# A change to a kernel

A Trainium2 kernel in Tile for eight cores. Each change is traced through the code before it is run; then its result is given, and at the end why.

## The inputs

From the reference program:

~~~python
kernel_name = 'mk_adaln_ffn_d1_seqx_r8_b09360'
~~~

The reference program's inputs, by name, type and shape, before any split over the cores:

~~~text
x: bfloat16 [4, 256, 256]
cond_1024: bfloat16 [4, 128]
L0_cond_W3: bfloat16 [128, 256]
L0_cond_b3: bfloat16 [256]
L0_cond_W2: bfloat16 [256, 256]
L0_cond_b2: bfloat16 [256]
L0_ffn_ln_w: bfloat16 [256]
L0_ffn_ff_ln_w: bfloat16 [256]
L0_ffn_wq: bfloat16 [256, 2048]
L0_ffn_wk: bfloat16 [256, 512]
L0_ffn_wv: bfloat16 [256, 512]
L0_ffn_wo: bfloat16 [2048, 256]
L0_ffn_wg: bfloat16 [256, 16]
L0_ffn_w1: bfloat16 [16, 256, 256]
L0_ffn_w3: bfloat16 [16, 256, 256]
L0_ffn_w2: bfloat16 [16, 256, 256]
~~~

## The kernel

This version passes the check below.

~~~python
from contextlib import ExitStack
import ml_dtypes
import numpy as np
import concourse.bass as bass
import concourse.tile as tile
from concourse import mybir
F32 = mybir.dt.float32
BF = mybir.dt.bfloat16
ACT = mybir.ActivationFunctionType
ALU = mybir.AluOpType
AX = mybir.AxisListType
NEG = -1.0e30
PAD = -3.0e38
EPS = 1e-05
def input_shard_spec():
    ab = ("core_a", "core_b")
    return {"x": (ab, None, None), "cond_1024": (ab, None)}
def _tokens(par):
    own, oth = np.arange(128) * 2 + par, np.arange(128) * 2 + 1 - par
    return own, np.concatenate([oth[0:64], own[0:64], oth[64:128], own[64:128]])
def _mask(par):
    own, tok = _tokens(par)
    return np.where(tok[None, 0:128] <= own[0:64, None], 0.0, NEG).astype(np.float32)
def _const_core():
    half = 32
    inv = (1.0 / 150000.0 ** (np.arange(half, dtype=np.float32) / np.float32(half))).astype(np.float32)
    ang = np.arange(256, dtype=np.float32)[:, None] * inv[None, :]
    cos, sin = np.cos(ang).astype(np.float32), np.sin(ang).astype(np.float32)
    tab = np.concatenate([cos, cos, -sin, sin], 1)
    res = []
    for par in range(2):
        own, tok = _tokens(par)
        res.append(np.concatenate([tab[tok[0:128]], tab[tok[128:256]], tab[own] / 8.0, np.tile(_mask(par), (2, 1))], 1))
    return np.concatenate(res, 0).astype(ml_dtypes.bfloat16)
def _const_pick():
    res = np.zeros((4, 32, 2, 128), np.float32)
    for c in range(2):
        res[:, c, c] = 1.0
    return res.reshape(128, 256).astype(ml_dtypes.bfloat16)
def kernel(tc: tile.TileContext, ins: dict, outs: list) -> None:
    nc = tc.nc
    out = outs[0]
    x = ins["x"]
    cc_dram = nc.inline_tensor(_const_core(), name="cc_tab")
    pk_dram = nc.inline_tensor(_const_pick(), name="pk_tab")
    with ExitStack() as es:
        cp = es.enter_context(tc.sbuf_pool(name="cp", bufs=1))
        wp = es.enter_context(tc.sbuf_pool(name="wp", bufs=2))
        ps = es.enter_context(tc.psum_pool(name="ps", bufs=1))
        turn = [0]
        def bank(tag, shape, dt=F32, n=None):
            if n is None:
                n = turn[0]
                turn[0] += 1
            else:
                n += base
            return ps.tile(shape, dt, name="t_" + tag, tag=f"bank{n % 8}", bufs=1)
        def row(key):
            return ins[key][:].rearrange("(o n) -> o n", o=1)
        rows = cp.tile([1, 5, 256], BF, name="rows")
        w3c = cp.tile([128, 256], BF, name="w3c")
        x_sb = cp.tile([128, 2, 256], BF, name="x_sb")
        w2c = cp.tile([128, 2, 256], BF, name="w2c")
        condT = cp.tile([128, 1], BF, name="condT")
        nc.sync.dma_start(x_sb[:], x[0, :, :].rearrange("(t p) n -> p t n", p=128))
        nc.sync.dma_start(condT[:], ins["cond_1024"][:, :].rearrange("o p -> p o"))
        nc.sync.dma_start(w3c[:], ins["L0_cond_W3"][:, :])
        nc.sync.dma_start(w2c[:], ins["L0_cond_W2"][:, :].rearrange("(k p) n -> p k n", p=128))
        cols = cp.tile([128, 2, 2, 1], BF, name="cols")
        def load_col(j, key):
            nc.sync.dma_start(cols[:, j], ins[key][:].rearrange("(k p o) -> p k o", p=128, o=1))
        load_col(0, "L0_cond_b2")
        wk = cp.tile([128, 2, 512], BF, name="wk")
        nc.sync.dma_start(wk[:], ins["L0_ffn_wk"][:, :].rearrange("(k p) n -> p k n", p=128))
        load_col(1, "L0_ffn_ln_w")
        wq = [cp.tile([128, 2, 512], BF, name=f"wq{b}") for b in range(4)]
        wqv = ins["L0_ffn_wq"][:, :].rearrange("(k p) (b n) -> b p k n", p=128, b=4)
        for b in range(2):
            nc.sync.dma_start(wq[b][:], wqv[b])
        nc.sync.dma_start(rows[:, 2, :], row("L0_cond_b2"))
        wv = cp.tile([128, 2, 512], BF, name="wv")
        nc.sync.dma_start(wv[:], ins["L0_ffn_wv"][:, :].rearrange("(k p) n -> p k n", p=128))
        for b in range(2, 4):
            nc.sync.dma_start(wq[b][:], wqv[b])
        nc.sync.dma_start(rows[:, 4, :], row("L0_ffn_ff_ln_w"))
        wg = cp.tile([128, 2, 16], BF, name="wg")
        nc.sync.dma_start(wg[:], ins["L0_ffn_wg"][:, :].rearrange("(k p) n -> p k n", p=128))
        wo = cp.tile([128, 16, 256], BF, name="wo")
        nc.sync.dma_start(wo[:], ins["L0_ffn_wo"][:, :].rearrange("(k p) n -> p k n", p=128))
        wm = {}
        for q in range(4):
            for key in ("w1", "w3", "w2"):
                wm[key, q] = cp.tile([128, 4, 2, 256], BF, name=f"{key}_{q}")
                for k in range(2):
                    nc.sync.dma_start(
                        wm[key, q][:, :, k, :],
                        ins["L0_ffn_" + key][4 * q : 4 * q + 4, 128 * k : 128 * k + 128, :].rearrange("e p n -> p e n"),
                    )
        es.enter_context(tc.manual_schedule(engines={mybir.EngineType.PE, mybir.EngineType.Activation, mybir.EngineType.DVE, mybir.EngineType.Pool}))
        ones = cp.tile([128, 128], BF, name="ones")
        nc.vector.memset(ones[:], 1.0)
        nc.scalar.preload_act_table_set("natural_log_exp_and_others")
        epsc = cp.tile([128, 1], F32, name="epsc")
        nc.vector.memset(epsc[:], EPS)
        frac = cp.tile([128, 1], BF, name="frac")
        nc.vector.memset(frac[:], 1.0 / 256.0)
        apar = nc.scalar.partition_id() % 2
        ident = cp.tile([128, 128], BF, name="ident")
        nc.gpsimd.dma_start(rows[:, 1, :], row("L0_cond_b3"))
        nc.gpsimd.memset(ident[:], 0.0)
        nc.gpsimd.affine_select(ident[:], ident[:], pattern=[[-1, 128]], compare_op=ALU.not_equal, fill=1.0, base=0, channel_multiplier=1)
        gpar = nc.gpsimd.partition_id() % 2
        cc = cp.tile([128, 512], BF, name="cc")
        nc.gpsimd.dma_start(cc[:], cc_dram[bass.ds(gpar * 128, 128), :])
        picks = cp.tile([128, 2, 128], BF, name="picks")
        nc.gpsimd.dma_start(picks[:].rearrange("p h k -> p (h k)"), pk_dram[:, :])
        shift = cp.tile([128, 128], BF, name="shift")
        nc.gpsimd.memset(shift[:], 0.0)
        nc.gpsimd.affine_select(shift[:], shift[:], pattern=[[-1, 128]], compare_op=ALU.not_equal, fill=1.0, base=-64, channel_multiplier=1)
        nident = cp.tile([128, 128], BF, name="nident")
        nc.gpsimd.memset(nident[:], 0.0)
        nc.gpsimd.affine_select(nident[:], nident[:], pattern=[[-1, 128]], compare_op=ALU.not_equal, fill=-1.0, base=0, channel_multiplier=1)
        x_own = cp.tile([128, 256], BF, name="x_own")
        nc.gpsimd.dma_start(x_own[:, None, :], x[0, :, :].rearrange("(p two) n -> p two n", two=2)[:, bass.ds(gpar, 1), :])
        rhs = [cp.tile([128, 192], BF, name=f"rhs{j}") for j in range(2)]
        mx = [cp.tile([128, 2, 2, 32], BF, name=f"mx{j}") for j in range(2)]
        for j in range(2):
            nc.vector.memset(mx[j][:], 0.0)
        v_sb = cp.tile([128, 2, 8, 64], BF, name="v_sb")
        lg = cp.tile([128, 32], F32, name="lg")
        nc.vector.memset(lg[:], PAD)
        t8 = cp.tile([128, 8], F32, name="t8")
        nc.vector.memset(t8[:], PAD)
        one1 = ones[0:1, 0:1]
        near = cc[:, 384:512]
        def keep_warm(n, w=4, b=None):
            pw = bank("b", [128, w, 128], n=b)
            for _ in range(n):
                nc.tensor.matmul(pw[:], lhsT=ones[:], rhs=ones[:, None, :].broadcast_to([128, w, 128]), start=True, stop=True)
        keep_warm(4)
        keep_warm(1, 2)
        pxt = bank("a", [128, 2, 256], BF)
        for t in range(2):
            for k in range(2):
                nc.tensor.transpose(pxt[:, k, 128 * t : 128 * t + 128], x_sb[:, t, 128 * k : 128 * k + 128], ident[:])
        xT = cp.tile([128, 2, 256], BF, name="xT")
        pxv = pxt[:].rearrange("p k (q two) -> p k two q", two=2)
        nc.scalar.copy(xT[:, :, None, 64:192], pxv[:, :, bass.ds(apar, 1), :])
        nc.scalar.copy(
            xT[:].rearrange("p k (r i) -> p k r i", r=4)[:, :, 0:4:3, :],
            pxv[:, :, bass.ds(apar * (-1) + 1, 1), :].rearrange("p k two (r i) -> p k (two r) i", r=2),
        )
        pvs = bank("a", [128, 2])
        for k in range(2):
            for t in range(2):
                nc.tensor.matmul(pvs[:, k : k + 1], lhsT=x_sb[:, t, 128 * k : 128 * k + 128], rhs=frac[:], start=(t == 0), stop=(t == 1))
        keep_warm(1, 1)
        pq = bank("o", [128, 2])
        for k in range(2):
            nc.tensor.matmul(pq[:, k : k + 1], lhsT=w3c[:, 128 * k : 128 * k + 128], rhs=condT[:], start=True, stop=False)
            nc.tensor.matmul(pq[:, k : k + 1], lhsT=rows[:, 1, 128 * k : 128 * k + 128], rhs=one1, start=False, stop=True)
        qe = cp.tile([128, 2], F32, name="qe")
        nc.vector.tensor_scalar(qe[:], pq[:], 0.0, 256.0, ALU.max, ALU.mult)
        keep_warm(5, 1)
        w2s = cp.tile([128, 2, 256], BF, name="w2s")
        s2 = cp.tile([128, 2], BF, name="s2")
        nc.vector.tensor_tensor(s2[:], pvs[:], qe[:], ALU.mult)
        for k in range(2):
            nc.vector.tensor_scalar(w2s[:, k, :], w2c[:, k, :], qe[:, k : k + 1], None, ALU.mult)
        cT = cp.tile([128, 2, 256], BF, name="cT")
        hT = cp.tile([128, 2, 256], BF, name="hT")
        sq = cp.tile([128, 2, 256], BF, name="sq")
        pct = [bank("a", [128, 256]) for _ in range(2)]
        def c_mm(m):
            for k in range(2):
                nc.tensor.matmul(pct[m][:], lhsT=w2s[:, k, 128 * m : 128 * m + 128], rhs=xT[:, k, :], start=(k == 0), stop=(k == 1))
        pbs = bank("o", [128, 2])
        for m in range(2):
            for k in range(2):
                nc.tensor.matmul(pbs[:, m : m + 1], lhsT=w2c[:, k, 128 * m : 128 * m + 128], rhs=s2[:, k : k + 1], start=(k == 0), stop=(k == 1))
        bcol = cp.tile([128, 2], F32, name="bcol")
        nc.vector.tensor_tensor(bcol[:], pbs[:], cols[:, 0, :, 0], ALU.add)
        lncol = cp.tile([128, 2], F32, name="lncol")
        nc.vector.tensor_copy(lncol[:], cols[:, 1, :, 0])
        keep_warm(1, 1)
        c_mm(0)
        c_mm(1)
        pco = bank("a", [128, 256])
        for k in range(2):
            nc.tensor.matmul(pco[:], lhsT=xT[:, k, 64:192], rhs=w2s[:, k, :], start=(k == 0), stop=False)
            nc.tensor.matmul(pco[:], lhsT=s2[:, k : k + 1].broadcast_to([128, 128]), rhs=w2c[:, k, :], start=False, stop=False)
        nc.scalar.activation(cT[:, 0, :], pct[0][:], ACT.Relu, bias=bcol[:, 0:1])
        nc.vector.tensor_scalar(cT[:, 1, :], pct[1][:], bcol[:, 1:2], 0.0, ALU.add, ALU.max)
        nc.scalar.activation(hT[:, 0, :], cT[:, 0, :], ACT.Copy, scale=lncol[:, 0:1])
        nc.vector.tensor_scalar(hT[:, 1, :], cT[:, 1, :], lncol[:, 1:2], None, ALU.mult)
        nc.scalar.activation(sq[:, 0, :], cT[:, 0, :], ACT.Square)
        nc.vector.tensor_tensor(sq[:, 1, :], cT[:, 1, :], cT[:, 1, :], ALU.mult)
        hTo = hT[:, :, 64:192]
        q_sb = [cp.tile([128, 4, 128], BF, name=f"q_sb{b}") for b in range(4)]
        qf = [cp.tile([128, 8, 64], BF, name=f"qf{b}") for b in range(4)]
        qr = [cp.tile([128, 8, 64], BF, name=f"qr{b}") for b in range(4)]
        def key_tile(t):
            return [(slice(0, 128), slice(0, 128))] if t == 0 else [(slice(0, 64), slice(192, 256)), (slice(64, 128), slice(128, 192))]
        def keyed(w, t):
            pt = bank("b", [128, 8, 64])
            for k in range(2):
                for rows_o, cols in key_tile(t):
                    nc.tensor.matmul(pt[rows_o], lhsT=hT[:, k, cols], rhs=w[:, k, :], start=(k == 0), stop=(k == 1))
            return pt
        pk = [keyed(wk, 0)]
        pss = bank("o", [128, 3])
        for t in range(3):
            for rows_o, cols in key_tile(t) if t < 2 else [(slice(0, 128), slice(64, 192))]:
                for k in range(2):
                    nc.tensor.matmul(pss[rows_o, t : t + 1], lhsT=sq[:, k, cols], rhs=ones[:, 0:1], start=(k == 0), stop=(k == 1))
        kb = cp.tile([128, 2, 8, 64], BF, name="kb")
        nc.vector.tensor_copy(kb[:, 0], pk[0][:])
        lms = cp.tile([128, 3], F32, name="lms")
        nc.scalar.activation(lms[:], pss[:], ACT.Ln, bias=epsc[:], scale=1.0 / 256.0)
        rinv = cp.tile([128, 3], F32, name="rinv")
        nc.scalar.activation(rinv[:], lms[:], ACT.Exp, scale=-0.5)
        def proj_mms(b):
            pqh = bank("a", [128, 8, 64])
            for k in range(2):
                nc.tensor.matmul(pqh[:], lhsT=hTo[:, k, :], rhs=wq[b][:, k, :], start=(k == 0), stop=(k == 1))
            return pqh
        def proj_out(b, pqh):
            nc.scalar.copy(qf[b][:], pqh[:])
        def proj(b):
            proj_out(b, proj_mms(b))
        proj(0)
        pk.append(keyed(wk, 1))
        nc.tensor.matmul(pco[:], lhsT=ones[0:1, 0:128], rhs=rows[:, 2, :], start=False, stop=True)
        nc.scalar.copy(kb[:, 1], pk[1][:])
        tab = cp.tile([128, 3, 2, 64], BF, name="tab")
        for t in (2, 0, 1):
            nc.vector.tensor_scalar(tab[:, t].rearrange("p c d -> p (c d)"), cc[:, 128 * t : 128 * t + 128], rinv[:, t : t + 1], None, ALU.mult)
        kk = cp.tile([128, 2, 8, 64], BF, name="kk")
        kT = [cp.tile([128, 2, 256], BF, name=f"kT{b}") for b in range(4)]
        def rope_k(g0, n, parts=(0, 1), e2=nc.vector):
            gs = slice(g0, g0 + n)
            if 1 not in parts:
                kcu[g0] = [wp.tile([128, 2, n, 64], BF, name=f"{nm}_{g0}", bufs=1) for nm in ("kc", "ku")]
            elif 0 in parts:
                kcu[g0] = [wp.tile([128, 2, n, 64], BF, name=nm) for nm in ("kc", "ku")]
            kc, ku = kcu[g0]
            if 0 in parts:
                nc.vector.tensor_tensor(kc[:], kb[:, :, gs, :], tab[:, 0:2, None, 0, :].broadcast_to([128, 2, n, 64]), ALU.mult)
                for ts in (slice(0, 1), slice(1, 2)) if e2 is nc.gpsimd else (slice(0, 2),):
                    for lo, hi in ((0, 32), (32, 0)):
                        sin = tab[:, ts, None, 1, lo : lo + 32].broadcast_to([128, ts.stop - ts.start, n, 32])
                        e2.tensor_tensor(ku[:, ts, :, lo : lo + 32], kb[:, ts, gs, hi : hi + 32], sin, ALU.mult)
            if 1 in parts:
                nc.vector.tensor_tensor(kk[:, :, gs, :], kc[:], ku[:], ALU.add)
        kcu = {}
        def trans_k(b, copy=nc.scalar.copy, n=None):
            pkt = bank("o", [128, 2, 256], BF, n)
            for j in range(2):
                for t in range(2):
                    for i in range(2):
                        nc.tensor.transpose(pkt[64 * i : 64 * i + 64, j, 128 * t : 128 * t + 128], kk[:, t, 2 * b + j, :], ident[:])
            copy(kT[b][:], pkt[:])
        pT = {}
        oT = [cp.tile([128, 4, 128], BF, name=f"oT{b}") for b in range(4)]
        def rope_q(b, fast, parts=(0, 1, 2), qc=None, qu=None):
            e = nc.vector if fast else nc.gpsimd
            if 0 in parts:
                qc = wp.tile([128, 8, 64], BF, name="qc")
                e.tensor_tensor(qc[:], qf[b][:], tab[:, 2, None, 0, :].broadcast_to([128, 8, 64]), ALU.mult)
            if 1 in parts:
                qu = wp.tile([128, 8, 64], BF, name="qu")
                e.tensor_tensor(qu[:, :, 0:32], qf[b][:, :, 32:64], tab[:, 2, None, 1, 0:32].broadcast_to([128, 8, 32]), ALU.mult)
                e.tensor_tensor(qu[:, :, 32:64], qf[b][:, :, 0:32], tab[:, 2, None, 1, 32:64].broadcast_to([128, 8, 32]), ALU.mult)
            if 2 in parts:
                e.tensor_tensor(qr[b][:], qc[:], qu[:], ALU.add)
            return qu if parts == (1,) else qc
        def trans_q_mms(b, n=None):
            pqt = bank("o", [128, 4, 128], BF, n)
            for c in range(4):
                nc.tensor.transpose(pqt[:, c, :], qr[b][:, 2 * c : 2 * c + 2, :], ident[:])
            return pqt
        def trans_q(b, n=None):
            nc.scalar.copy(q_sb[b][:], trans_q_mms(b, n)[:])
        def halves(i):
            return slice(64 * i, 64 * i + 64)
        def scores_near(b, n0=None, n1=None):
            p1 = [bank("a", [128, 4, 128], n=n) for n in (n0, n1)]
            for i, pick in ((0, ident), (1, shift)):
                nc.tensor.matmul(p1[i][:], lhsT=pick[halves(i), :], rhs=near[halves(i), None, :].broadcast_to([64, 4, 128]), start=True, stop=False)
            for c in range(4):
                for i in range(2):
                    nc.tensor.matmul(p1[i][:, c, :], lhsT=q_sb[b][halves(i), c, :], rhs=kT[b][halves(i), c // 2, 0:128], start=False, stop=(c == 3))
            m = mx[b % 2]
            for i in range(2):
                nc.vector.tensor_reduce(m[:, :, i, 0:2], p1[i][:].rearrange("p (g c) k -> p g c k", c=2), axis=AX.X, op=ALU.max)
        def scores_far(b, n=None):
            m = mx[b % 2]
            m1 = wp.tile([128, 4], BF, name="m1")
            m1s = wp.tile([128, 4], BF, name="m1s")
            p1b = bank("a", [128, 4, 128], n=n)
            if True:
                nc.tensor.matmul(p1b[:], lhsT=ident[:], rhs=near[:, None, :].broadcast_to([128, 4, 128]), start=True, stop=False)
            for c in range(4):
                for i in range(2):
                    nc.tensor.matmul(p1b[halves(i), c, :], lhsT=q_sb[b][halves(i), c, 64:128], rhs=kT[b][halves(i), c // 2, 128:256], start=False, stop=(c == 3))
            far = p1b
            nc.vector.tensor_reduce(m1[:], far[:], axis=AX.X, op=ALU.max)
            nc.vector.tensor_copy(m1s[64:128, :], m1[0:64, :])
            for i, far_max in ((1, m1), (0, m1s)):
                nc.vector.tensor_tensor(m[64:128, :, i, 0:2], m[64:128, :, i, 0:2], far_max[64:128, :].rearrange("p (g c) -> p g c", c=2), ALU.max)
        def trans_max(b, n):
            pm = bank("o", [128, 192], n=n)
            flat = mx[b % 2][:].rearrange("p g i c -> p (g i c)")
            nc.tensor.matmul(pm[:, 0:128], lhsT=flat, rhs=nident[:], start=True, stop=True)
            nc.tensor.matmul(pm[:, 128:192], lhsT=flat, rhs=nident[:, 64:128], start=True, stop=True)
            nc.vector.tensor_copy(rhs[b % 2][:], pm[:])
        p2s = {}
        def exps_main(b, g):
            if g == 0:
                p2s[b] = [[bank("b", [128, 2, 192], n=2 * gg + i) for i in range(2)] for gg in range(2)]
            p2 = p2s[b][g]
            cs = slice(2 * g, 2 * g + 2)
            for i in range(2):
                nc.tensor.matmul(p2[i][:, :, 0:128], lhsT=kT[b][halves(i), g, 0:128], rhs=q_sb[b][halves(i), cs, :], start=True, stop=False)
            for i in range(2):
                nc.tensor.matmul(p2[i][:, :, 128:192], lhsT=kT[b][halves(i), g, 128:256], rhs=q_sb[b][halves(i), cs, 64:128], start=False, stop=False)
            for i in range(2):
                nc.tensor.matmul(
                    p2[i][:].rearrange("p c (r q) -> p c r q", q=64)[:, :, 0:3:2, :],
                    lhsT=near[halves(i), :],
                    rhs=ident[halves(i), None, None, halves(i)].broadcast_to([64, 2, 2, 64]),
                    start=False,
                    stop=False,
                )
        def exps(b):
            pT[b] = wp.tile([128, 2, 2, 2, 192], BF, name="pT")
            for c in range(2):
                for j in range(4):
                    rows_j = slice(32 * j, 32 * j + 32)
                    nc.tensor.matmul(p2s[b][j // 2][j % 2][:, c, :], lhsT=picks[rows_j, c, :], rhs=rhs[b % 2][rows_j, :], start=False, stop=(c == 1), tile_position=(32 * j, 0))
            for g in range(2):
                for i in range(2):
                    nc.scalar.activation(pT[b][:, g, i], p2s[b][g][i][:], ACT.Exp)
        def values(b, n0, n1, g0=0, n=2):
            pr = bank("o", [128, 2 * n, 128], n=n0)
            po = bank("o", [128, 2 * n, 128], n=n1)
            for g in range(g0, g0 + n):
                cs = slice(2 * (g - g0), 2 * (g - g0) + 2)
                for dst, lhs in ((pr, lambda far: ones[:, 0:64]), (po, lambda far: v_sb[:, far, 2 * b + g, :])):
                    for far in range(2):
                        ks = slice(128 * far, 128 + 64 * far)
                        for i in range(2):
                            nc.tensor.matmul(dst[halves(i), cs, 64 * far : 128], lhsT=lhs(far), rhs=pT[b][:, g, i, :, ks], start=(g == g0 and far == 0), stop=(g == g0 + n - 1 and far == 1))
            return oT[b][:, 2 * g0 : 2 * g0 + 2 * n, :], po, pr
        def inverted(*sums):
            logs = []
            for dst, po, pr in sums:
                logs.append(wp.tile(list(pr.shape), F32, name="ln_s"))
                nc.scalar.activation(logs[-1][:], pr[:], ACT.Ln)
            out_s = []
            for (dst, po, pr), ln_s in zip(sums, logs):
                rb = wp.tile(list(pr.shape), BF, name="rb")
                nc.scalar.activation(rb[:], ln_s[:], ACT.Exp, scale=-1.0)
                out_s.append((dst, po, rb))
            return out_s
        def scaled(dst, po, rb):
            nc.vector.tensor_tensor(dst, po[:], rb[:], ALU.mult)
        def wo_sum(b, cs):
            for c in cs:
                nc.tensor.matmul(px2[:], lhsT=oT[b][:, c, :], rhs=wo[:, 4 * b + c, :], start=False, stop=(b == 3 and c == 3))
        def load_v_mms(t):
            return keyed(wv, t)
        def load_v_out(t, pv):
            nc.scalar.activation(v_sb[:, t], pv[:], ACT.Copy, scale=rinv[:, t : t + 1])
        qc0 = rope_q(0, True, (0,))
        qu0 = rope_q(0, True, (1,))
        rope_k(0, 2, (0,), nc.gpsimd)
        rope_q(0, True, (2,), qc0, qu0)
        rope_k(0, 2, (1,), nc.gpsimd)
        proj(1)
        rope_q(1, False)
        c_own = cp.tile([128, 256], F32, name="c_own")
        nc.scalar.activation(c_own[:], pco[:], ACT.Relu)
        load_v_mm = [load_v_mms(0)]
        pj2 = proj_mms(2)
        trans_q(0)
        rope_k(2, 2, (0,))
        trans_k(0, nc.vector.tensor_copy)
        rope_k(2, 2, (1,))
        load_v_out(0, load_v_mm[0])
        proj_out(2, pj2)
        rope_q(2, False)
        rope_k(4, 4, (0,))
        proj(3)
        rope_q(3, False)
        scores_near(0)
        scores_far(0)
        c_hi = cp.tile([128, 256], BF, name="c_hi")
        c_lo = cp.tile([128, 256], BF, name="c_lo")
        nc.gpsimd.tensor_copy(c_hi[:], c_own[:])
        nc.gpsimd.tensor_tensor(c_lo[:], c_own[:], c_hi[:], ALU.subtract)
        trans_k(1)
        load_v_out(1, load_v_mms(1))
        trans_q(1)
        rope_k(4, 4, (1,))
        base = turn[0]
        res = None
        for g in range(2):
            exps_main(0, g)
        for b in range(4):
            trans_max(b, (4, 5, 4, 4)[b])
            if res:
                scaled(*res)
            if b < 3:
                scores_near(b + 1, *((5, 6), (6, 7), (5, 6))[b])
            else:
                px2 = bank("a", [128, 256], n=7)
                nc.tensor.matmul(px2[:], lhsT=ident[:], rhs=c_hi[:], start=True, stop=False)
                nc.tensor.matmul(px2[:], lhsT=ident[:], rhs=c_lo[:], start=False, stop=False)
                wo_sum(0, range(4))
            exps(b)
            if b < 3:
                scores_far(b + 1, (7, 5, 4)[b])
            if b == 0:
                trans_k(2, n=4)
            if b == 1:
                trans_q(3, 4)
            if b == 2:
                pf = bank("a", [128, 256], n=7)
                nc.tensor.matmul(pf[:], lhsT=ones[0:1, 0:128], rhs=rows[:, 4, :], start=True, stop=True)
                ffw = cp.tile([128, 256], BF, name="ffw")
                nc.scalar.copy(ffw[:], pf[:])
            if b < 3:
                exps_main(b + 1, 0)
            if b == 0:
                trans_k(3, nc.vector.tensor_copy, 5)
                trans_q(2, 6)
            if b < 3:
                (res,) = inverted(values(b, *((7, 4), (6, 7), (5, 6))[b]))
                exps_main(b + 1, 1)
        wo_sum(1, range(2))
        res = inverted(*[values(3, *((5, 4), (0, 1))[g], g, 1) for g in range(2)])
        wo_sum(1, range(2, 4))
        wo_sum(2, range(4))
        for g in range(2):
            scaled(*res[g])
            wo_sum(3, range(2 * g, 2 * g + 2))
        keep_warm(2, 4, 2)
        h2 = cp.tile([128, 256], BF, name="h2")
        nc.vector.tensor_tensor(h2[:], px2[:], ffw[:], ALU.mult)
        junk = cp.tile([128, 256], BF, name="junk")
        ss2 = cp.tile([128, 1], F32, name="ss2")
        nc.scalar.activation(junk[:], px2[:], ACT.Square, accum_out=ss2[:])
        lms2 = cp.tile([128, 1], F32, name="lms2")
        nc.scalar.activation(lms2[:], ss2[:], ACT.Ln, bias=epsc[:], scale=1.0 / 256.0)
        ri2 = cp.tile([128, 1], F32, name="ri2")
        nc.scalar.activation(ri2[:], lms2[:], ACT.Exp, scale=-0.5)
        nc.scalar.preload_act_table_set("silu_and_others")
        h2u = cp.tile([128, 2, 128], BF, name="h2u")
        for k in range(2):
            pu = bank("o", [128, 128], BF, n=(3, 6)[k])
            nc.tensor.transpose(pu[:], h2[:, 128 * k : 128 * k + 128], ident[:])
            nc.vector.tensor_copy(h2u[:, k, :], pu[:])
        xx = cp.tile([128, 256], F32, name="xx")
        diag = cp.tile([128, 128], BF, name="diag")
        nc.vector.tensor_scalar(diag[:], ident[:], ri2[:], None, ALU.mult)
        h2T = cp.tile([128, 2, 128], BF, name="h2T")
        ribc = cp.tile([128, 128], BF, name="ribc")
        sg = {}
        acc2 = cp.tile([128, 256], F32, name="acc2")
        mine = cp.tile([128, 256], BF, name="mine")
        hg = cp.tile([128, 6, 2, 128], BF, name="hg")
        def up_mms(e0, n, n1, n3):
            pp = {"w1": bank("a", [128, 2 * n, 128], n=n1), "w3": bank("a", [128, 2 * n, 128], n=n3)}
            for key in ("w1", "w3"):
                order = [(k, i) for k in range(2) for i in range(2 * n)] if e0 == 0 else [(k, i) for i in range(2 * n) for k in range(2)]
                for k, i in order:
                    e, hc = e0 + i // 2, i % 2
                    h = hg[:, e - 10, k, :] if key == "w3" and e >= 10 else (h2T if e0 else h2u)[:, k, :]
                    if e0 == 0 and key == "w3" and (k, i) == order[2]:
                        normalise()
                    first, last = (k, i) == order[0], (k, i) == order[-1]
                    nc.tensor.matmul(pp[key][:, i, :], lhsT=wm[key, e // 4][:, e % 4, k, 128 * hc : 128 * hc + 128], rhs=h, start=first, stop=last)
            return pp
        def up_silu(e0, n, pp):
            si = wp.tile([128, 2 * n, 128], BF, name="si", bufs=3)
            nc.scalar.activation(si[:], pp["w1"][:], ACT.Silu)
            return si
        def up_gated(e0, n, pp, si):
            sg[e0] = wp.tile([128, 2 * n, 128], BF, name="sg", bufs=4)
            nc.vector.tensor_tensor(sg[e0][:], pp["w3"][:], si[:], ALU.mult)
        def up(e0, n, n1, n3):
            pp = up_mms(e0, n, n1, n3)
            up_gated(e0, n, pp, up_silu(e0, n, pp))
        pys = {}
        def down(e0, n, *banks):
            for e in range(e0, e0 + n):
                pys[e] = bank("o", [128, 256], n=banks[e - e0]) if e <= 10 else pys[10]
                for hc in range(2):
                    nc.tensor.matmul(pys[e][:], lhsT=sg[e0][:, 2 * (e - e0) + hc, :], rhs=wm["w2", e // 4][:, e % 4, hc, :], start=(hc == 0 and e <= 10), stop=(hc == 1 and (e < 10 or e == 15)))
        def add_up(e0):
            for e in (e0, e0 + 1):
                g = gate[:, e : e + 1]
                if e % 2 == 0:
                    nc.vector.scalar_tensor_tensor(xx[:], pys[e][:], g, xx[:], ALU.mult, ALU.add)
                elif e == 1:
                    nc.scalar.activation(acc2[:], pys[e][:], ACT.Copy, scale=g)
                else:
                    yg = wp.tile([128, 256], F32, name="yg", bufs=3)
                    nc.scalar.activation(yg[:], pys[e][:], ACT.Copy, scale=g)
                    nc.gpsimd.tensor_tensor(acc2[:], acc2[:], yg[:], ALU.add)
        every = cp.tile([128, 8, 256], BF, name="every")
        cgs = ExitStack()
        cg = cgs.enter_context(tc.collective(replica_groups=[list(range(8))], shared_outs=[every[:]], sems=2))
        close_cg = cgs.close
        def normalise():
            for k in range(2):
                ph2 = bank("o", [128, 128], n=(2, 5)[k])
                nc.tensor.matmul(ph2[:], lhsT=h2[:, 128 * k : 128 * k + 128], rhs=diag[:], start=True, stop=True)
                nc.vector.tensor_copy(h2T[:, k, :], ph2[:])
            pri = bank("o", [128, 128], n=0)
            nc.tensor.matmul(pri[:], lhsT=ones[:], rhs=diag[:], start=True, stop=True)
            nc.vector.tensor_copy(ribc[:], pri[:])
        pp0 = up_mms(0, 2, 4, 1)
        rib4 = ribc[:, None, :].broadcast_to([128, 4, 128])
        hid0 = cp.tile([128, 4, 128], F32, name="hid0")
        nc.vector.tensor_tensor(hid0[:], pp0["w1"][:], rib4, ALU.mult)
        si0 = wp.tile([128, 4, 128], BF, name="si", bufs=3)
        nc.scalar.activation(si0[:], hid0[:], ACT.Silu)
        plg = bank("o", [128, 16], n=3)
        for k in range(2):
            nc.tensor.matmul(plg[:], lhsT=h2T[:, k, :], rhs=wg[:, k, :], start=(k == 0), stop=(k == 1))
        nc.vector.tensor_copy(lg[:, 0:16], plg[:])
        top = cp.tile([128, 8], F32, name="top")
        nc.vector.max(top[:], lg[:, 0:16])
        nm = cp.tile([128, 1], F32, name="nm")
        nc.vector.tensor_scalar(nm[:], top[:, 0:1], -0.5, None, ALU.mult)
        si0r = cp.tile([128, 4, 128], BF, name="si0r")
        nc.vector.tensor_tensor(si0r[:], si0[:], rib4, ALU.mult)
        up_gated(0, 2, pp0, si0r)
        pp2 = up_mms(2, 2, 6, 5)
        si2 = up_silu(2, 2, pp2)
        th = cp.tile([128, 16], F32, name="th")
        nc.scalar.activation(th[:], lg[:, 0:16], ACT.Tanh, bias=nm[:], scale=0.5)
        nc.vector.tensor_copy(t8[:, 0:4], top[:, 0:4])
        zap = cp.tile([128, 32], F32, name="zap")
        nc.vector.match_replace(zap[:], t8[:], lg[:], 3.0e38)
        sel = cp.tile([128, 16], F32, name="sel")
        nc.vector.tensor_tensor(sel[:], zap[:, 0:16], lg[:, 0:16], ALU.not_equal)
        up_gated(2, 2, pp2, si2)
        den = cp.tile([128, 16], F32, name="den")
        nc.vector.tensor_scalar(den[:], th[:], -1.0, 1.0, ALU.mult, ALU.add)
        rden = cp.tile([128, 16], F32, name="rden")
        nc.vector.reciprocal(rden[:], den[:])
        ge = cp.tile([128, 16], F32, name="ge")
        nc.vector.scalar_tensor_tensor(ge[:], th[:], 1.0, rden[:], ALU.add, ALU.mult)
        gs = cp.tile([128, 16], F32, name="gs")
        gsum = cp.tile([128, 1], F32, name="gsum")
        nc.vector.scalar_tensor_tensor(gs[:], ge[:], 1.0, sel[:], ALU.mult, ALU.mult, accum_out=gsum[:])
        gr = cp.tile([128, 1], F32, name="gr")
        nc.vector.reciprocal(gr[:], gsum[:])
        gate = cp.tile([128, 16], F32, name="gate")
        nc.vector.tensor_scalar(gate[:], gs[:], gr[:], None, ALU.mult)
        gate_b = cp.tile([128, 6], BF, name="gate_b")
        nc.vector.tensor_copy(gate_b[:], gate[:, 10:16])
        nc.vector.tensor_tensor(xx[:], px2[:], x_own[:], ALU.add)
        up(4, 2, 0, 2)
        down(0, 2, 4, 3)
        down(2, 2, 1, 6)
        add_up(0)
        up(6, 2, 7, 5)
        gbc = cp.tile([128, 6, 128], BF, name="gbc")
        for js in (slice(0, 2), slice(2, 6)):
            pg = bank("o", [128, js.stop - js.start, 128], n=0 if js.start == 0 else 3)
            for j in range(js.start, js.stop):
                nc.tensor.matmul(pg[:, j - js.start, :], lhsT=gate_b[:, j : j + 1].broadcast_to([128, 128]), rhs=ident[:], start=True, stop=True)
            nc.scalar.copy(gbc[:, js], pg[:])
        down(4, 2, 2, 4)
        add_up(2)
        for js in (slice(0, 2), slice(2, 6)):
            nc.vector.tensor_tensor(hg[:, js], h2T[:, None].broadcast_to([128, js.stop - js.start, 2, 128]), gbc[:, js, None, :].broadcast_to([128, js.stop - js.start, 2, 128]), ALU.mult)
        up(8, 2, 0, 7)
        down(6, 2, 3, 5)
        add_up(4)
        up(10, 2, 1, 6)
        down(8, 2, 0, 7)
        add_up(6)
        up(12, 2, 2, 4)
        down(10, 2, 1, None)
        add_up(8)
        up(14, 1, 6, 3)
        up(15, 1, 5, 2)
        nc.vector.tensor_tensor(xx[:], xx[:], acc2[:], ALU.add)
        down(12, 2)
        down(14, 1)
        down(15, 1)
        nc.vector.tensor_tensor(mine[:], pys[15][:], xx[:], ALU.add)
        for half, recv in enumerate(cg.sems):
            rows_h = slice(64 * half, 64 * half + 64)
            cg.remote_dma_broadcast_einops(every[rows_h], mine[rows_h], remote_sem=recv, repeat="R p f -> S p R f")
        for half, recv in enumerate(cg.sems):
            cg.wait_inc(recv, 16, acquire=[every[64 * half : 64 * half + 64]])
        close_cg()
        ov = out[:, :, :].rearrange("b (p two) n -> p b (two n)", two=2)
        ev = every[:].rearrange("p (b two) n -> p b (two n)", two=2)
        nc.sync.dma_start(out=ov[0:64], in_=ev[0:64])
        nc.sync.dma_start(out=ov[64:128], in_=ev[64:128])
~~~

## The check

Each version is built for the chip and then run in the instruction-level simulator with its race detector on. The run must end, and the outputs must be finite and agree with the reference within bounds. A version can fail by a data race, a semaphore race, a deadlock, NaN or inf, wrong values, a read of memory that it has not written, or a refusal by the build. The simulator fills memory that was never written with NaN and refuses most reads of bytes that still belong to an earlier tile. Tile gives a tile its slot at its first write; tiles of one tag take their slots in the order in which the code first writes them, while other ready work may be reordered; a deadlock over slots is found when the kernel is built.

## Change 1, to the kernel above

~~~diff
--- before.py
+++ after.py
@@ -462,6 +462,7 @@
             nc.tensor.transpose(pu[:], h2[:, 128 * k : 128 * k + 128], ident[:])
             nc.vector.tensor_copy(h2u[:, k, :], pu[:])
         xx = cp.tile([128, 256], F32, name="xx")
+        nc.vector.tensor_tensor(xx[:], px2[:], x_own[:], ALU.add)
         diag = cp.tile([128, 128], BF, name="diag")
         nc.vector.tensor_scalar(diag[:], ident[:], ri2[:], None, ALU.mult)
         h2T = cp.tile([128, 2, 128], BF, name="h2T")
@@ -513,41 +514,42 @@
         cgs = ExitStack()
         cg = cgs.enter_context(tc.collective(replica_groups=[list(range(8))], shared_outs=[every[:]], sems=2))
         close_cg = cgs.close
+        pris = []
         def normalise():
+            pri = bank("o", [128, 128], n=0)
+            nc.tensor.matmul(pri[:], lhsT=ones[:], rhs=diag[:], start=True, stop=True)
+            pris.append(pri)
             for k in range(2):
                 ph2 = bank("o", [128, 128], n=(2, 5)[k])
                 nc.tensor.matmul(ph2[:], lhsT=h2[:, 128 * k : 128 * k + 128], rhs=diag[:], start=True, stop=True)
                 nc.vector.tensor_copy(h2T[:, k, :], ph2[:])
-            pri = bank("o", [128, 128], n=0)
-            nc.tensor.matmul(pri[:], lhsT=ones[:], rhs=diag[:], start=True, stop=True)
-            nc.vector.tensor_copy(ribc[:], pri[:])
         pp0 = up_mms(0, 2, 4, 1)
         rib4 = ribc[:, None, :].broadcast_to([128, 4, 128])
         hid0 = cp.tile([128, 4, 128], F32, name="hid0")
-        nc.vector.tensor_tensor(hid0[:], pp0["w1"][:], rib4, ALU.mult)
+        nc.vector.tensor_tensor(hid0[:], pp0["w1"][:], pris[0][:, None, :].broadcast_to([128, 4, 128]), ALU.mult)
         si0 = wp.tile([128, 4, 128], BF, name="si", bufs=3)
         nc.scalar.activation(si0[:], hid0[:], ACT.Silu)
         plg = bank("o", [128, 16], n=3)
         for k in range(2):
             nc.tensor.matmul(plg[:], lhsT=h2T[:, k, :], rhs=wg[:, k, :], start=(k == 0), stop=(k == 1))
+        pp = {2: up_mms(2, 2, 6, 5), 4: up_mms(4, 2, 0, 2), 6: up_mms(6, 2, 7, 3)}
         nc.vector.tensor_copy(lg[:, 0:16], plg[:])
         top = cp.tile([128, 8], F32, name="top")
         nc.vector.max(top[:], lg[:, 0:16])
         nm = cp.tile([128, 1], F32, name="nm")
         nc.vector.tensor_scalar(nm[:], top[:, 0:1], -0.5, None, ALU.mult)
-        si0r = cp.tile([128, 4, 128], BF, name="si0r")
-        nc.vector.tensor_tensor(si0r[:], si0[:], rib4, ALU.mult)
-        up_gated(0, 2, pp0, si0r)
-        pp2 = up_mms(2, 2, 6, 5)
-        si2 = up_silu(2, 2, pp2)
         th = cp.tile([128, 16], F32, name="th")
         nc.scalar.activation(th[:], lg[:, 0:16], ACT.Tanh, bias=nm[:], scale=0.5)
+        si = {e0: up_silu(e0, 2, pp[e0]) for e0 in (2, 4, 6)}
+        nc.vector.tensor_copy(ribc[:], pris[0][:])
         nc.vector.tensor_copy(t8[:, 0:4], top[:, 0:4])
         zap = cp.tile([128, 32], F32, name="zap")
         nc.vector.match_replace(zap[:], t8[:], lg[:], 3.0e38)
+        si0r = cp.tile([128, 4, 128], BF, name="si0r")
+        nc.vector.tensor_tensor(si0r[:], si0[:], rib4, ALU.mult)
         sel = cp.tile([128, 16], F32, name="sel")
         nc.vector.tensor_tensor(sel[:], zap[:, 0:16], lg[:, 0:16], ALU.not_equal)
-        up_gated(2, 2, pp2, si2)
+        up_gated(0, 2, pp0, si0r)
         den = cp.tile([128, 16], F32, name="den")
         nc.vector.tensor_scalar(den[:], th[:], -1.0, 1.0, ALU.mult, ALU.add)
         rden = cp.tile([128, 16], F32, name="rden")
@@ -563,33 +565,37 @@
         nc.vector.tensor_scalar(gate[:], gs[:], gr[:], None, ALU.mult)
         gate_b = cp.tile([128, 6], BF, name="gate_b")
         nc.vector.tensor_copy(gate_b[:], gate[:, 10:16])
-        nc.vector.tensor_tensor(xx[:], px2[:], x_own[:], ALU.add)
-        up(4, 2, 0, 2)
-        down(0, 2, 4, 3)
-        down(2, 2, 1, 6)
+        up_gated(2, 2, pp[2], si[2])
+        down(0, 2, 4, 6)
+        up_gated(4, 2, pp[4], si[4])
+        pp[8] = up_mms(8, 2, 7, 5)
+        down(2, 2, 0, 1)
         add_up(0)
-        up(6, 2, 7, 5)
+        si[8] = up_silu(8, 2, pp[8])
         gbc = cp.tile([128, 6, 128], BF, name="gbc")
-        for js in (slice(0, 2), slice(2, 6)):
-            pg = bank("o", [128, js.stop - js.start, 128], n=0 if js.start == 0 else 3)
+        for js, n in ((slice(0, 2), 6), (slice(2, 6), 4)):
+            pg = bank("o", [128, js.stop - js.start, 128], n=n)
             for j in range(js.start, js.stop):
                 nc.tensor.matmul(pg[:, j - js.start, :], lhsT=gate_b[:, j : j + 1].broadcast_to([128, 128]), rhs=ident[:], start=True, stop=True)
             nc.scalar.copy(gbc[:, js], pg[:])
-        down(4, 2, 2, 4)
+        up_gated(6, 2, pp[6], si[6])
+        down(4, 2, 2, 7)
         add_up(2)
-        for js in (slice(0, 2), slice(2, 6)):
+        def pre_gate(js):
             nc.vector.tensor_tensor(hg[:, js], h2T[:, None].broadcast_to([128, js.stop - js.start, 2, 128]), gbc[:, js, None, :].broadcast_to([128, js.stop - js.start, 2, 128]), ALU.mult)
-        up(8, 2, 0, 7)
-        down(6, 2, 3, 5)
+        pre_gate(slice(0, 2))
+        up_gated(8, 2, pp[8], si[8])
+        pre_gate(slice(2, 6))
+        up(10, 2, 3, 0)
+        down(6, 2, 6, 1)
         add_up(4)
-        up(10, 2, 1, 6)
-        down(8, 2, 0, 7)
+        up(12, 2, 4, 5)
+        down(8, 2, 2, 7)
         add_up(6)
-        up(12, 2, 2, 4)
         down(10, 2, 1, None)
         add_up(8)
-        up(14, 1, 6, 3)
-        up(15, 1, 5, 2)
+        up(14, 1, 3, 0)
+        up(15, 1, 4, 6)
         nc.vector.tensor_tensor(xx[:], xx[:], acc2[:], ALU.add)
         down(12, 2)
         down(14, 1)
~~~

### Trace

1. The diff, hunk by hunk.
 - `xx = px2 + x_own` moves up on VectorE, before `diag`. It touches the `px2` bank (n=7) and `xx`.
 - `normalise()` now writes `pri` (n=0) first, stores it in `pris`, and no longer copies it to `ribc`.
 - `hid0` multiplies `pp0["w1"]` (n=4) by `pris[0]` instead of `rib4`.
 - `up_mms` for experts 2, 4 and 6 is issued straight after `plg`, on banks 6/5, 0/2 and 7/3.
 - The `ribc` copy, three `up_silu` calls, `si0r` and `up_gated(0)` are rearranged. Tags `si` (bufs=3) and `sg` (bufs=4) are involved.
 - The later `up`, `down`, `pg` and `pre_gate` calls get new order and banks. Bank numbers below are relative to `base`.

2. The early `xx`. `px2` takes its last matmul in `wo_sum(3, ...)` with `stop=(b == 3 and c == 3)`, and `h2` already reads it on the same engine. `x_own` arrives by a Pool-issued DMA near the start, and Tile makes the wait. One input is PSUM (`px2`) and one is SBUF. The first later write of `xx` is in `add_up(0)`, on the same queue. This move closes, and it also ends the use of bank 7 before `pp[6]` needs it.

3. `normalise()` runs inside `up_mms(0, 2, 4, 1)`, at the third `w3` matmul. `diag` is written earlier on VectorE. Bank 0 last held `pr` of `values(3, 0, 1, 1, 1)`, whose reader is the `Ln` in `inverted`, so it is free. `ph2` takes banks 2 and 5: bank 2 held the `keep_warm(2, 4, 2)` tile, and bank 5 held a `values(3)` sum already read. The `start=True` of `pri` clears only bank 0, so the open `w3` group in bank 1 keeps its bits.

4. `hid0`. The new line is `nc.vector.tensor_tensor(hid0[:], pp0["w1"][:], pris[0][:, None, :].broadcast_to([128, 4, 128]), ALU.mult)`. Where do the two inputs live? `pp0["w1"]` is `bank("a", [128, 4, 128], n=4)` and `pris[0]` is `bank("o", [128, 128], n=0)`. `bank` returns `ps.tile(...)`, and `ps` is `tc.psum_pool`. Both inputs are tensor operands in PSUM, each with 128 partitions. The second is a stride-0 broadcast over a full [128, 128] tile, so it is not a `[P, 1]` pointer scalar.
 The Trainium skill's PSUM page lets a VectorE instruction take at most one tensor input from PSUM. Given two, it says, trn2 reads the second as zeros and reports no error. The exemptions it names are pointer scalars and the `MATCH_VALUE_LOAD` pairs, and this is neither.
 The old line read `rib4`, a view of `ribc`, which is a `cp` tile in SBUF. The removed copy to `ribc` was what kept this operand legal. The other VectorE two-input lines obey the rule; for example, `s2` has `pvs` with `qe`, `h2` has `px2` with `ffw`, `scaled` has `po` with the SBUF `rb`, and `add_up` has `pys` with `xx`. This operand pair breaks a hardware rule on every schedule.

5. What would follow if the instruction were accepted and behaved as the page says? `hid0` would be all zero, `Silu(0)` is 0, so `si0`, `si0r` and `sg[0]` would be 0. Experts 0 and 1 would contribute nothing to `xx` and `acc2`, giving finite wrong values. An executor that ignored the port rule would compute the right product.

6. Bank 0 again: `up_mms(4, 2, 0, 2)` is written before the code line `nc.vector.tensor_copy(ribc[:], pris[0][:])`. Can the slot wait close a cycle? PE waits at `pp[4]["w1"]` for `pri` to be released. VectorE reaches the copy through `hid0`, `lg`, `top` and `nm`. These need `pp0`, `pri` and `plg`, all issued by PE before `pp[2]`. None needs `pp[4]`, so there is no cycle. `pp[6]["w3"]` on bank 3 waits for the `lg` copy of `plg`, which closes by the same chain.

7. Tag `si`, three slots, four live candidates: `si0`, `si[2]`, `si[4]`, `si[6]`. `si[6]` waits for `si0r` to read `si0`. VectorE reaches `si0r` after `ribc`, `t8` and `zap`, which need nothing from `si[6]`. `th` on ScalarE waits only for `lg` and `nm`. `si[8]` takes the slot of `si[2]`, freed by `up_gated(2)`. The tag is safe.

8. `ribc` is written by the copy before `si0r` reads it through `rib4`, both on VectorE, with Tile's semaphore. Its bytes exist before the first read.

9. Later banks, by their prior reader.
 - `down(0)`: bank 4 by `hid0`, bank 6 by `si[2]`.
 - `pp[8]`: bank 7 by `si[6]`, bank 5 by `up_gated(2)`.
 - `down(2)`: bank 0 by `si[4]`, bank 1 by `up_gated(0)`.
 - `pg`: bank 6 by the `acc2` copy, bank 4 by the `xx` add.
 - `down(4)`: bank 2 by `up_gated(4)`, bank 7 by `si[8]`.
 - `up(10)`: bank 3 by `up_gated(6)`, bank 0 by `add_up(2)`.
 - `down(6)`: bank 6 by the `gbc` copy, bank 1 by `add_up(2)`.
 - `up(12)`: bank 4 by the `gbc` copy, bank 5 by `up_gated(8)`.
 - `down(8)`: banks 2 and 7 by `add_up(4)`.
 - `down(10)`: bank 1 by `add_up(6)`, then held to the end; no later tile uses 1.
 - `up(14)`: banks 3 and 0 by `up(10)`. `up(15)`: bank 4 by `up(12)`, bank 6 by `add_up(6)`.
 Each reader stands earlier in the code.

10. Tag `sg`, four slots: `sg[8]` needs `down(0)`, `sg[10]` needs `down(2)`, `sg[12]` needs `down(4)`, `sg[14]` needs `down(6)` and `sg[15]` needs `down(8)`. Each stands before the write that waits for it. `hg` is fully written by both `pre_gate` calls before `up(10)` reads it.

11. Weighing. Slots, banks and order all hold. The one fault is the pair of PSUM tensor inputs in `hid0`, certain on every schedule. An operand rule that the builder checks is met first when the instruction is built, ahead of any value. If no check of the builder catches it, wrong values from zeros come next; a run that ignores the rule would pass. The forecast is a refusal by the build.

Verdict before the run: the build refuses it (chance of passing: 25 in 100).

### Result

The version was refused by the build.

~~~text
AssertionError: tensor_tensor: in0 and in1 cannot both be in PSUM; an instruction reads at most one non-scalar input from PSUM (copy one to SBUF first)
~~~

## Trying a fix

Step 4 found this fault: the message's in0 is `pp0["w1"]` and its in1 is the broadcast of `pris[0]`, both PSUM tensors in `hid0`. The `ribc` copy has to come before `hid0`, which then reads `rib4` from SBUF; `si0r` needs the same copy.

~~~diff
--- before.py
+++ after.py
@@ -527,5 +527,6 @@
         rib4 = ribc[:, None, :].broadcast_to([128, 4, 128])
         hid0 = cp.tile([128, 4, 128], F32, name="hid0")
-        nc.vector.tensor_tensor(hid0[:], pp0["w1"][:], pris[0][:, None, :].broadcast_to([128, 4, 128]), ALU.mult)
+        nc.vector.tensor_copy(ribc[:], pris[0][:])
+        nc.vector.tensor_tensor(hid0[:], pp0["w1"][:], rib4, ALU.mult)
         si0 = wp.tile([128, 4, 128], BF, name="si", bufs=3)
         nc.scalar.activation(si0[:], hid0[:], ACT.Silu)
@@ -542,5 +543,4 @@
         nc.scalar.activation(th[:], lg[:, 0:16], ACT.Tanh, bias=nm[:], scale=0.5)
         si = {e0: up_silu(e0, 2, pp[e0]) for e0 in (2, 4, 6)}
-        nc.vector.tensor_copy(ribc[:], pris[0][:])
         nc.vector.tensor_copy(t8[:, 0:4], top[:, 0:4])
         zap = cp.tile([128, 32], F32, name="zap")
~~~

`hid0` now has one PSUM input and one SBUF input, and bank 0 is released before `pp[4]` needs it. No new tile or bank is added. The remaining risk is a slot wait hidden by the refusal: `pp[6]` on bank 3 waits for the later `lg` copy, and `si[6]` waits for the later `si0r`. Neither reader depends on its waiter, and the other bank turns close, so a pass is likely. Chance of passing: 86 in 100.

The patched version passed the check.

The run confirms that the patched version builds and stays correct in the simulator, and that the waits on bank 3 and `si[6]` close; it was not run on a chip. The patch cures the fault. It gives up the direct PSUM read and the late place of the `ribc` copy, which stands before `hid0` on VectorE again. An `nc.scalar.copy` at that place is another mend, untested.

## Why change 1 failed

The deciding rule is that one VectorE instruction takes at most one tensor input from PSUM; the Trainium skill's PSUM page states it, and the builder asserts it. Before the change, `nc.vector.tensor_copy(ribc[:], pri[:])` in `normalise()` protected `hid0`: its second input was `rib4`, a view of the SBUF tile `ribc`. No other printed `tensor_tensor` has two PSUM inputs.

On a chip. The build refuses this version, so no program exists and nothing reaches a chip.

The trace in hindsight. The forecast was right. Step 4 decided it: it traced both inputs through `bank`, ruled out the scalar exemption and named the removed copy as the former protection.

Step 9 holds when recounted against the code: each bank's prior reader is the one it names.

The result settles step 11's doubt whether a builder check catches the pair. The refused build did not test the slot, bank and order findings of steps 6 to 10. The patched version keeps those banks and tags and passed the check; its `ribc` copy stands earlier, so step 6's wait chain on bank 0 is shorter there and its longer form was not run.

To carry over. When a change lets a VectorE instruction read a PSUM tile directly, check which memory holds its other tensor input; a broadcast of a full tile is not a scalar operand.
